# A change to a kernel

A Trainium2 kernel in Tile for eight cores. Each change is traced through the code before it is run; then its result is given, and at the end why.

## The inputs

From the reference program:

~~~python
kernel_name = 'mk_prb_d2_jaxref_r8_9c1601'
~~~

The reference program's inputs, by name, type and shape, before any split over the cores:

~~~text
L0_attn_hidden_states: bfloat16 [2, 1024, 256]
L0_attn_q_w: bfloat16 [256, 256]
L0_attn_q_b: bfloat16 [256]
L0_attn_k_w: bfloat16 [256, 256]
L0_attn_k_b: bfloat16 [256]
L0_attn_v_w: bfloat16 [256, 256]
L0_attn_v_b: bfloat16 [256]
L0_attn_o_w: bfloat16 [256, 256]
L0_attn_o_b: bfloat16 [256]
L0_ffn_W_up: bfloat16 [1024, 256]
L0_ffn_W_gate: bfloat16 [1024, 256]
L0_ffn_W_down: bfloat16 [256, 1024]
L1_attn_q_w: bfloat16 [256, 256]
L1_attn_k_w: bfloat16 [256, 256]
L1_attn_v_w: bfloat16 [256, 256]
L1_attn_q_b: bfloat16 [256]
L1_attn_k_b: bfloat16 [256]
L1_attn_v_b: bfloat16 [256]
L1_attn_out_w: bfloat16 [256, 256]
L1_attn_out_b: bfloat16 [256]
L1_ffn_SU_ug: bfloat16 [256]
L1_ffn_SU_dp: bfloat16 [1024]
L1_ffn_Wscale_ug: bfloat16 [2048]
L1_ffn_Wscale_dp: bfloat16 [256]
L1_ffn_W_up: bfloat16 [1024, 256]
L1_ffn_W_gate: bfloat16 [1024, 256]
L1_ffn_W_down: bfloat16 [256, 1024]
~~~

## The kernel

This version passes the check below.

~~~python
import ml_dtypes
import numpy as np
from concourse import mybir
import concourse.bass as bass
AF = mybir.ActivationFunctionType
OP = mybir.AluOpType
AX = mybir.AxisListType
BF = mybir.dt.bfloat16
F32 = mybir.dt.float32
ALL = ("core_a", "core_b", "hbm")
GROUPS = [list(range(8))]
def input_shard_spec():
    spec = {"L0_attn_hidden_states": ("core_a", ("core_b", "hbm"), None)}
    for n in ("L0_attn_q_w", "L0_attn_k_w", "L0_attn_v_w", "L0_attn_o_w",
              "L1_attn_q_w", "L1_attn_k_w", "L1_attn_v_w", "L1_attn_out_w",
              "L0_ffn_W_up", "L0_ffn_W_gate",
              "L1_ffn_W_up", "L1_ffn_W_gate", "L1_ffn_W_down"):
        spec[n] = (ALL, None)
    spec["L0_ffn_W_down"] = (None, ALL)
    spec["L1_ffn_Wscale_dp"] = (ALL,)
    return spec
def _hadamard(n):
    h = np.ones((1, 1), np.float32)
    while h.shape[0] < n:
        h = np.block([[h, h], [h, -h]])
    return h.astype(np.float32)
def kernel(tc, ins, outs):
    nc = tc.nc
    V, S, G, PE, SP = nc.vector, nc.scalar, nc.gpsimd, nc.tensor, nc.sync
    out = outs[0]
    of = out[:, :, :].flatten_outer_dims()
    p = np.arange(128)
    h128 = _hadamard(128)
    eye = np.eye(128, dtype=np.float32)
    blk = (p[:, None] // 16 == p[None, :] // 16).astype(np.float32)
    cst_a = nc.inline_tensor(np.concatenate([eye, -eye], 1).astype(ml_dtypes.bfloat16), name="cst_a")
    rep = ((p[:, None] % 32 == 16) & (p[:, None] // 32 == p[None, :] // 32)).astype(np.float32)
    cst_b = nc.inline_tensor(np.concatenate([blk, h128, -h128, rep], 1).astype(ml_dtypes.bfloat16), name="cst_b")
    inv = 1.0 / 10000.0 ** (np.arange(0, 16, 2, dtype=np.float32) / 16)
    ang = np.arange(1024, dtype=np.float32)[None, :] * inv[p % 8][:, None].astype(np.float32)
    sgn = np.where(p % 16 < 8, -1.0, 1.0)[:, None]
    rope = np.zeros((128, 4, 2, 256), np.float32)
    rope[:, :, 0, :] = np.cos(ang).reshape(128, 4, 256)
    rope[:, :, 1, :] = (np.sin(ang) * sgn).reshape(128, 4, 256)
    rope_d = nc.inline_tensor(rope.transpose(1, 0, 2, 3).copy(), name="rope_tab")
    ET = mybir.EngineType
    with tc.sbuf_pool(name="sb", bufs=1) as sb, \
            tc.manual_schedule(engines={ET.PE, ET.Activation, ET.DVE, ET.Pool, ET.SP}):
        def T(shape, dt, name):
            return sb.tile(shape, dt, name=name)
        def mm(o, l, r, first, last=False):
            PE.matmul(o, lhsT=l, rhs=r, start=first, stop=last, skip_group_check=True)
        def fl(ap):
            return ap.rearrange("p a b -> p (a b)")
        LQ, LK, SHIFT = 745.0, 330.0, 45.0
        gshape = {"efl": [128, 8, 6], "ekr": [128, 8, 512], "easum": [128, 8, 3], "e0": [128, 8, 8, 32], "e2u": [128, 8, 256], "e2g": [128, 8, 256],
                  "ekv": [128, 8, 34], "e2b": [128, 8, 256], "e1": [128, 12, 8, 32], "e3a": [128, 8, 512], "ek0": [128, 8, 256],
                  "ev": [128, 8, 512], "ek1": [128, 8, 256], "e3b": [128, 8, 256], "fin0": [128, 8, 256],
                  "fin1": [128, 8, 256], "fin2": [128, 8, 256]}
        gat = {n: T(sh, F32 if n in ("easum", "ekv", "efl") else BF, n) for n, sh in gshape.items()}
        cctx = tc.collective(replica_groups=GROUPS, shared_outs=[t[:] for t in gat.values()], sems=len(gat))
        cc = cctx.__enter__()
        gsem = dict(zip(gat, cc.sems))
        def bcast(n, src, pat="R p f -> S p R f", dst=None):
            dst = gat[n][:] if dst is None else dst
            cc.remote_dma_broadcast_einops(dst, src, remote_sem=gsem[n], repeat=pat)
            cc.wait_inc(gsem[n], 16, acquire=[dst])
        u0 = T([128, 3, 256], BF, "u0")
        SP.dma_start(out=u0[:, 0, :], in_=ins["L0_ffn_W_up"][:, :])
        SP.dma_start(out=u0[:, 1, :], in_=ins["L0_ffn_W_gate"][:, :])
        SP.dma_start(out=u0[:, 2, :].rearrange("p (t e) -> p t e", t=2),
                     in_=ins["L0_ffn_W_down"][:, :].rearrange("(t p) e -> p t e", p=128))
        ca = T([128, 256], BF, "ca")
        SP.dma_start(out=ca[:], in_=cst_a[:, :])
        wn0 = T([128, 256], BF, "wn0")
        x = T([128, 2, 256], BF, "x")
        SP.dma_start(out=x[:], in_=ins["L0_attn_hidden_states"][0, :, :].rearrange("(t p) d -> p t d", p=128))
        for i, n in enumerate(("q", "k", "v", "o")):
            (SP, SP, G, G)[i].dma_start(out=wn0[32 * i:32 * i + 32, :], in_=ins[f"L0_attn_{n}_w"][:, :])
        cbm = T([128, 512], BF, "cbm")
        ident, nident = ca[:, 0:128], ca[:, 128:256]
        mask, had, nhad = cbm[:, 0:128], cbm[:, 128:256], cbm[:, 256:384]
        rowb = T([128, 8, 256], BF, "rowb")
        V.memset(rowb[:], 0.0)
        rows = {}
        for i, n in enumerate(("L0_attn_k_b", "L0_attn_v_b", "L0_attn_q_b", "L0_attn_o_b", "L1_attn_k_b",
                               "L1_attn_v_b", "L1_attn_q_b", "L1_attn_out_b")):
            rows[n] = rowb[:, i, :]
        def row_dma(n):
            SP.dma_start(out=rows[n][0:1, :], in_=ins[n][:].unsqueeze(0))
        for n in ("L0_attn_k_b", "L0_attn_v_b", "L0_attn_q_b"):
            row_dma(n)
        wn1 = T([128, 256], BF, "wn1")
        for i, n in enumerate(("q", "k", "v", "out")):
            SP.dma_start(out=wn1[32 * i:32 * i + 32, :], in_=ins[f"L1_attn_{n}_w"][:, :])
        u1 = T([128, 2, 256], BF, "u1")
        brA = T([12, 128], BF, "brA")
        SP.dma_start(out=cbm[:], in_=cst_b[:, :])
        SP.dma_start(out=brA[2:4, :], in_=ins["L1_ffn_SU_ug"][:].rearrange("(t p) -> t p", t=2))
        SP.dma_start(out=brA[4:12, :], in_=ins["L1_ffn_SU_dp"][:].rearrange("(t p) -> t p", t=8))
        SP.dma_start(out=u1[:, 0, :], in_=ins["L1_ffn_W_up"][:, :])
        SP.dma_start(out=u1[:, 1, :], in_=ins["L1_ffn_W_gate"][:, :])
        for n in ("L0_attn_o_b", "L1_attn_k_b", "L1_attn_q_b", "L1_attn_v_b"):
            row_dma(n)
        pid_sp = SP.partition_id()
        cs = T([128, 2, 256], F32, "cs")
        pos = SP.snap(pid_sp % 4)
        SP.dma_start(out=cs[:].unsqueeze(0).rearrange("a p b c -> p a b c"),
                     in_=rope_d[bass.ds(pos, 1), :, :, :].rearrange("a p b c -> p a b c"))
        d1 = T([32, 1024], BF, "d1")
        SP.dma_start(out=d1[:], in_=ins["L1_ffn_W_down"][:, :])
        dsc = T([32, 1], BF, "dsc")
        SP.dma_start(out=dsc[:], in_=ins["L1_ffn_Wscale_dp"][:].unsqueeze(1))
        row_dma("L1_attn_out_b")
        wrm = T([128, 512], BF, "wrm")
        V.memset(wrm[:], 0.0)
        ones = T([128, 256], BF, "ones")
        V.memset(ones[:], 0.0)
        V.memset(ones[0:1, :], 1.0)
        rsw = T([128, 2, 256], BF, "rsw")
        V.memset(rsw[:], 0.0)
        onesf = T([128, 128], F32, "onesf")
        V.memset(onesf[:], 1.0)
        pwr = T([128, 2], F32, "pwr")
        V.memset(pwr[:], -0.5)
        epsc = T([128, 1], F32, "epsc")
        V.memset(epsc[:], 1e-6)
        shift = T([128, 1], F32, "shift")
        V.memset(shift[:], -SHIFT)
        tiny = T([128, 256], BF, "tiny")
        G.memset(tiny[:], 1e-36)
        va = T([128, 2, 2, 130], BF, "va")
        V.memset(va[:, :, :, 128:130], 1.0)
        pid_v = V.partition_id()
        b4 = V.snap((pid_v // 4) * 4)
        b41 = V.snap((pid_v // 4) * 4 + 1)
        dum = T([128, 1], F32, "dum")
        S.activation(dum[:], epsc[:], AF.Exp)
        psa = tc.psum_pool(name="psa", bufs=1)
        pa = psa.__enter__()
        nps = [0]
        def PS(bank, shape, dt, name):
            nps[0] += 1
            return pa.tile(shape, dt, name=name, tag=f"p{nps[0]}", bufs=1, offset=2048 * bank)
        def warm(n, cols=512, bank=7):
            w = PS(bank, [128, 512], F32, "w")
            for _ in range(n):
                mm(w[:, 0:cols], wrm[:, 0:128], wrm[:, 0:cols], True, True)
        asum = T([128, 3], F32, "asum")
        ajunk = T([128, 3, 256], BF, "ajunk")
        for i in range(3):
            S.activation(ajunk[:, i, :], u0[:, i, :], AF.Abs, accum_out=asum[:, i:i + 1])
        easum = gat["easum"]
        bcast("easum", asum[:])
        ln = {}
        def ln_stat(src, tag, t):
            if t == 0:
                ln[tag] = (T([128, 2, 2], F32, f"mv{tag}"), T([128, 2], F32, f"ve{tag}"), T([128, 2], F32, f"rs{tag}"))
            mv, ve, rs = ln[tag]
            st = T([128, 6], F32, f"st{tag}{t}")
            V.bn_stats(out=st[:], in_=src[t])
            V.bn_aggr(out=mv[:, t, :], in_=st[:])
            V.tensor_scalar(ve[:, t:t + 1], mv[:, t, 1:2], 1e-5, None, OP.add)
            G.tensor_tensor(rs[:, t:t + 1], ve[:, t:t + 1], pwr[:, 0:1], OP.pow)
        def ln_apply(src, tag, mid=None):
            mv, _, rs = ln[tag]
            xn = T([128, 2, 256], BF, f"xn{tag}")
            xt = T([128, 2, 256], BF, f"xt{tag}")
            pt = [PS((3, 4)[kt], [128, 2, 128], BF, f"pt{tag}{kt}") for kt in range(2)]
            for t in range(2):
                V.tensor_scalar(xn[:, t, :], src[t], mv[:, t, 0:1], rs[:, t:t + 1], OP.subtract, OP.mult)
                for kt in range(2):
                    PE.transpose(pt[kt][:, t, :], xn[:, t, 128 * kt:128 * kt + 128], ident)
                if t == 0 and mid:
                    mid()
            S.copy(xt[:, 0, :], fl(pt[0][:]))
            V.tensor_copy(xt[:, 1, :], fl(pt[1][:]))
            return xt
        xs = [x[:, t, :] for t in range(2)]
        warm(6)
        pw0 = PS(0, [128, 2, 128], BF, "pw0")
        for kt in range(2):
            PE.transpose(pw0[:, kt, :], wn0[:, 128 * kt:128 * kt + 128], ident)
        wt0 = T([128, 256], BF, "wt0")
        S.copy(wt0[:], fl(pw0[:]))
        e0 = gat["e0"]
        bcast("e0", wt0[:].rearrange("p (a c) -> p a c", c=32), "R p a c -> S p a R c")
        e0v = e0[:].rearrange("p (k m) r c -> p k m (r c)", k=2)
        ln_stat(xs, "0", 0)
        ln_stat(xs, "0", 1)
        warm(1)
        pas = PS(1, [128, 24], F32, "pas")
        mm(pas[:], onesf[:], fl(easum[:]), True, True)
        warm(5)
        tsum = T([128, 3], F32, "tsum")
        V.tensor_reduce(tsum[:], pas[:].rearrange("p (r c) -> p c r", c=3), AX.X, OP.add)
        scl = T([128, 3], F32, "scl")
        V.tensor_scalar(scl[:], tsum[:], 1.0 / 262144.0, 1e-8, OP.mult, OP.add)
        thr = T([128, 2, 3], F32, "thr")
        V.tensor_scalar(thr[:, 0, :], scl[:], 0.5, None, OP.mult)
        V.tensor_scalar(thr[:, 1, :], scl[:], -0.5, None, OP.mult)
        hs0 = thr[:, 0, 0:1]
        tq = T([128, 3, 2, 256], BF, "tq")
        wt2 = T([128, 3, 256], BF, "wt2")
        qps = {}
        def quant_a(i, bank):
            V.tensor_scalar(tq[:, i, 0, :], u0[:, i, :], thr[:, 0, i:i + 1], None, OP.is_gt)
            V.tensor_scalar(tq[:, i, 1, :], u0[:, i, :], thr[:, 1, i:i + 1], None, OP.is_lt)
            pw2 = qps[i] = PS(bank, [128, 2, 128], F32, "pw2")
            for h in range(2):
                mm(pw2[:, h, :], tq[:, i, 0, 128 * h:128 * h + 128], ident, h == 0)
                mm(pw2[:, h, :], tq[:, i, 1, 128 * h:128 * h + 128], nident, False, True)
        def quant_b(i):
            S.copy(wt2[:, i, :], fl(qps[i][:]))
            if i < 2:
                bcast(("e2u", "e2g")[i], wt2[:, i, :])
        quant_a(0, 2)
        quant_b(0)
        xt0 = ln_apply(xs, "0")
        e2 = [gat["e2u"][:].rearrange("p r (k c) -> p r k c", k=2), gat["e2g"][:].rearrange("p r (k c) -> p r k c", k=2)]
        e2b = gat["e2b"]
        h0 = T([128, 8, 256], BF, "h0")
        th = T([128, 4, 512], BF, "th")
        ta = T([128, 4, 512], BF, "ta")
        gg = T([128, 4, 512], BF, "gg")
        def ffn0_mm(i, fp, bank):
            pf = PS(bank, [128, 2, 256], F32, "pf")
            for f in range(2):
                for kt in range(2):
                    mm(pf[:, f, :], e2[i][:, 2 * fp + f, kt, :], xt0[:, kt, :], kt == 0 and f == 0, kt == 1)
            return pf
        ups = {}
        def ffn0_up(fp, bank):
            pf = ffn0_mm(0, fp, bank)
            S.activation(th[:, fp, :], fl(pf[:]), AF.Tanh, scale=hs0)
            ups[fp] = pf
        def ffn0_ta(fp):
            V.scalar_tensor_tensor(ta[:, fp, :], th[:, fp, :], 1.0, fl(ups[fp][:]), OP.add, OP.mult)
        def ffn0_gate_a(fp, bank):
            pf = ffn0_mm(1, fp, bank)
            S.activation(gg[:, fp, :], fl(pf[:]), AF.Copy, scale=cprod[:])
        def ffn0_gate_b(fp):
            V.tensor_tensor(fl(h0[:, 2 * fp:2 * fp + 2, :]), ta[:, fp, :], gg[:, fp, :], OP.mult)
        pk = [PS((1, 7)[t], [128, 256], F32, f"pk{t}") for t in range(2)]
        pv0 = PS(3, [128, 2, 256], F32, "pv0")
        mk = T([128, 2, 256], F32, "mk")
        kp = T([128, 2, 256], BF, "kp")
        for t in range(2):
            mm(pk[t][:], ones[:, 0:128], rows["L0_attn_k_b"], True)
            for kt in range(2):
                mm(pk[t][:], xt0[:, kt, 128 * t:128 * t + 128], e0v[:, kt, 1, :], False, kt == 1)
            S.activation(mk[:, t, :], pk[t][:], AF.Relu, scale=-1.0)
        quant_a(1, 5)
        quant_b(1)
        quant_a(2, 6)
        for t in range(2):
            mm(pv0[:, t, :], ones[:, 0:128], rows["L0_attn_v_b"], t == 0)
            for kt in range(2):
                mm(pv0[:, t, :], xt0[:, kt, 128 * t:128 * t + 128], e0v[:, kt, 2, :], False, kt == 1)
        for t in range(2):
            S.activation(mk[:, t, :], mk[:, t, :], AF.Exp, scale=-1.0)
            V.scalar_tensor_tensor(kp[:, t, :], pk[t][:], 0.0, mk[:, t, :], OP.max, OP.add)
        S.copy(va[:, :, :, 0:128], pv0[:].rearrange("p t (m c) -> p t m c", m=2))
        quant_b(2)
        par = T([128, 2], F32, "par")
        pm = mask.rearrange("p (a b) -> p a b", b=32)
        for e in range(2):
            V.tensor_reduce(par[:, e:e + 1], pm[:, :, 16 * e:16 * e + 1].rearrange("p a b -> p (a b)"), AX.X, OP.max)
        pid_g = G.partition_id()
        wsc = ins["L1_ffn_Wscale_ug"][:].rearrange("(a r p) -> a r p", a=2, r=8)
        G.dma_start(out=brA[0:2, :].unsqueeze(1), in_=wsc[:, bass.ds(pid_g, 1), :])
        cprod = T([128, 1], F32, "cprod")
        ffn0_up(0, 2)
        ffn0_up(1, 0)
        G.tensor_scalar(cprod[:], scl[:, 0:1], scl[:, 1:2], scl[:, 2:3], OP.mult, OP.mult)
        G.tensor_scalar(cprod[:], cprod[:], 0.5, None, OP.mult)
        pw1 = PS(3, [128, 2, 128], BF, "pw1")
        for kt in range(2):
            PE.transpose(pw1[:, kt, :], wn1[:, 128 * kt:128 * kt + 128], ident)
        wt1 = T([128, 2, 192], BF, "wt1")
        S.copy(wt1[:, :, 0:128], pw1[:])
        wsrc = pw1[:, :, 0:64].rearrange("p k (g a d) -> p k g a d", a=2, d=8)
        wsv = wt1[:, :, 128:192].rearrange("p k (g a d) -> p k g a d", a=2, d=8)
        for a in range(2):
            S.copy(wsv[:, :, :, a, :], wsrc[:, :, :, 1 - a, :])
        pc = PS(1, [128, 2, 130], F32, "pc")
        for t in range(2):
            for m in range(2):
                mm(pc[:, m, :], kp[:, t, 128 * m:128 * m + 128], va[:, t, m, :], m == 0 and t == 0, t == 1)
        kvm = T([128, 2, 128], F32, "kvm")
        V.tensor_tensor(kvm[:], pc[:, :, 0:128], mask.unsqueeze(1).to_broadcast([128, 2, 128]), OP.mult)
        kvs = T([128, 2, 17], F32, "kvs")
        V.tensor_copy(kvs[:, :, 16:17], pc[:, :, 128:129])
        V.tensor_reduce(kvs[:, :, 0:16], kvm[:].rearrange("p m (h e) -> p m e h", h=8), AX.X, OP.add)
        ekv = gat["ekv"]
        bcast("ekv", fl(kvs[:]))
        bcast("e2b", wt2[:, 2, :])
        e1 = gat["e1"]
        e1v = e1[:].rearrange("p (k m) r c -> p k m (r c)", k=2)
        bcast("e1", wt1[:].rearrange("p a (m c) -> p (a m) c", c=32), "R p a c -> S p a R c")
        ffn0_ta(0)
        warm(1, 512, 6)
        ffn0_ta(1)
        pq = PS(4, [128, 2, 256], F32, "pq")
        for m in range(2):
            mm(pq[:, m, :], rows["L0_attn_q_b"][:, 128 * m:128 * m + 128], ones[:, :], m == 0)
            for kt in range(2):
                mm(pq[:, m, :], e0v[:, kt, 0, 128 * m:128 * m + 128], xt0[:, kt, :], False, kt == 1)
        mq = T([128, 2, 256], F32, "mq")
        rq = T([128, 2, 256], F32, "rq")
        qp = T([128, 2, 256], BF, "qp")
        S.activation(mq[:], pq[:], AF.Relu, scale=-1.0)
        warm(1, 256, 6)
        ffn0_up(2, 5)
        S.activation(mq[:], mq[:], AF.Exp, scale=-1.0)
        S.activation(rq[:], pq[:], AF.Relu)
        G.tensor_tensor(fl(qp[:]), fl(rq[:]), fl(mq[:]), OP.add)
        warm(1, 512, 6)
        ffn0_ta(2)
        ffn0_up(3, 3)
        warm(1, 512, 6)
        pcb = PS(7, [128, 12], BF, "pcb")
        PE.transpose(pcb[:], brA[:], ident[0:12, 0:12])
        cb = T([128, 12], F32, "cb")
        S.copy(cb[:], pcb[:])
        su_ug, su_dp = cb[:, 2:4], cb[:, 4:12]
        du = T([128, 2, 128], BF, "du")
        for i in range(2):
            G.tensor_scalar(du[:, i, :], ident, cb[:, i:i + 1], (1.0 / 32.0, 1.0 / 16.0)[i], OP.mult, OP.mult)
        dscf = T([32, 1], F32, "dscf")
        G.tensor_scalar(dscf[:], dsc[:], 1.0 / 32.0, None, OP.mult)
        dd = T([32, 32], BF, "dd")
        G.tensor_scalar(dd[:], ident[0:32, 0:32], dscf[:], None, OP.mult)
        for i, n in enumerate(("L1_attn_k_b", "L1_attn_q_b")):
            for a in range(2):
                G.tensor_copy(rsw[0:1, i, :].rearrange("p (g a d) -> p g a d", a=2, d=8)[:, :, a, :],
                              rows[n][0:1, :].rearrange("p (g a d) -> p g a d", a=2, d=8)[:, :, 1 - a, :])
        ffn0_gate_a(0, 2)
        ffn0_gate_a(1, 0)
        ffn0_gate_a(2, 5)
        y0 = [PS((6, 7)[t], [128, 256], F32, f"y0{t}") for t in range(2)]
        for t in range(2):
            mm(y0[t][:], ones[:, 0:128], rows["L0_attn_o_b"], True)
            mm(y0[t][:], ident, x[:, t, :], False)
        def ffn0_down(fs, ts=(0, 1)):
            for f in fs:
                for t in ts:
                    mm(y0[t][:], h0[:, f, 128 * t:128 * t + 128], e2b[:, f, :], False, f == 7)
        kvt = T([128, 34], F32, "kvt")
        V.tensor_reduce(kvt[:], ekv[:, bass.ds(b4, 4), :].rearrange("p r f -> p f r"), AX.X, OP.add)
        kbd = T([128, 2, 8, 17], BF, "kbd")
        V.tensor_tensor(kbd[:], mask.rearrange("p (h e) -> p h e", h=8)[:, :, 0].unsqueeze(1).unsqueeze(3).to_broadcast([128, 2, 8, 17]),
                        kvt[:].rearrange("p (m f) -> p m f", m=2).unsqueeze(2).to_broadcast([128, 2, 8, 17]), OP.mult)
        ffn0_ta(3)
        ffn0_gate_b(0)
        an = T([128, 2, 256], BF, "an")
        rz0 = T([128, 2, 16], F32, "rz0")
        pn = []
        for t in range(2):
            pn.append(PS((1, 4)[t], [128, 16, 17], F32, f"pn{t}"))
            for m in range(2):
                mm(pn[t][:, 8 * m:8 * m + 8, :], qp[:, m, 128 * t:128 * t + 128], kbd[:, m, :, :], m == 0, True)
        ffn0_gate_a(3, 3)
        for t in range(2):
            V.tensor_scalar(rz0[:, t, :], pn[t][:, :, 16], 1e-6, None, OP.add)
        ffn0_gate_b(1)
        for t in range(2):
            V.reciprocal(rz0[:, t, :], rz0[:, t, :])
        for t in range(2):
            V.tensor_tensor(an[:, t, :].rearrange("p (h e) -> p h e", h=16), pn[t][:, :, 0:16],
                            rz0[:, t, :].unsqueeze(2).to_broadcast([128, 16, 16]), OP.mult)
        ffn0_down(range(2))
        pu1 = PS(0, [128, 4, 128], F32, "pu1")
        for i in range(2):
            for kt in range(2):
                mm(pu1[:, 2 * i + kt, :], u1[:, i, 128 * kt:128 * kt + 128], du[:, i, :], i == 0 and kt == 0, True)
        ut = T([128, 4, 128], BF, "ut")
        S.copy(ut[:], pu1[:])
        utv = ut[:].rearrange("p (i k) c -> p i k c", i=2)
        ffn0_down(range(2, 4))
        pat = PS(1, [128, 2, 256], BF, "pat")
        for t in range(2):
            for m in range(2):
                PE.transpose(pat[:, m, 128 * t:128 * t + 128], an[:, t, 128 * m:128 * m + 128], ident)
        ffn0_gate_b(2)
        ffn0_gate_b(3)
        at0 = T([128, 2, 256], BF, "at0")
        V.tensor_copy(at0[:], pat[:])
        ffn0_down(range(4, 6))
        for t in range(2):
            ffn0_down(range(6, 8), (t,))
            for m in range(2):
                mm(y0[t][:], at0[:, m, 128 * t:128 * t + 128], e0v[:, m, 3, :], False, m == 1)
        pd1 = PS(5, [128, 8, 32], F32, "pd1")
        for t in range(8):
            mm(pd1[:, t, :], d1[:, 128 * t:128 * t + 128], dd[:], t == 0, True)
        dt_ = T([128, 256], BF, "dt_")
        S.copy(dt_[:], fl(pd1[:]))
        ph1 = PS(2, [128, 2, 2, 128], F32, "ph1")
        for k2 in range(2):
            for kt in range(2):
                mm(ph1[:, :, k2, :], nhad if (k2 == 1 and kt == 1) else had, utv[:, :, kt, :], k2 == 0 and kt == 0, kt == 1)
        wt3 = T([128, 2, 2, 128], BF, "wt3")
        for k2 in range(2):
            S.activation(wt3[:, :, k2, :], ph1[:, :, k2, :], AF.Copy, scale=su_ug[:, k2:k2 + 1])
        e3a = gat["e3a"]
        e3av = e3a[:].rearrange("p r (i k c) -> p r i k c", i=2, k=2)
        ys = [y0[t][:] for t in range(2)]
        ln_stat(ys, "1", 0)
        ln_stat(ys, "1", 1)
        bcast("e3a", wt3[:].rearrange("p a b c -> p (a b c)"))
        vb = T([128, 8, 16, 32], BF, "vb")
        G.memset(vb[:, :, :, 16:32], 0.0)
        G.memset(vb[:, :, :, 16:17], 1.0)
        warm(2, 512, 0)
        wa = T([128, 256], F32, "wa")
        def down_first():
            warm(1, 512, 0)
            ph2 = PS(0, [128, 256], F32, "ph2")
            mm(ph2[:], had, dt_[:], True, True)
            S.copy(wa[:], ph2[:])
            proj_b(pq0, 0, "L1_attn_q_b", 0)
        x1 = T([128, 2, 256], F32, "x1")
        def half(pp, j):
            return pp[j][:] if isinstance(pp, list) else pp[:, j, :]
        def proj_b(pp, mi, n, m):
            bs = (rows[n], rsw[:, 1 - mi, :])
            for j in range(2):
                mm(half(pp, j), bs[j][:, 128 * m:128 * m + 128], ones[:, :], j == 0 or isinstance(pp, list))
        def proj(pp, mi, m):
            for j, mm_ in enumerate((mi, mi + 4)):
                for kt in range(2):
                    mm(half(pp, j), e1v[:, kt, mm_, 128 * m:128 * m + 128], xt1[:, kt, :], False, kt == 1)
        pk0 = [PS((5, 1)[j], [128, 256], F32, f"pk0{j}") for j in range(2)]
        pq0 = PS(2, [128, 2, 256], F32, "pq0")
        proj_b(pk0, 1, "L1_attn_k_b", 0)
        xt1 = ln_apply(ys, "1", down_first)
        kT = T([128, 2, 256], BF, "kT")
        qT = T([128, 2, 256], BF, "qT")
        ek = [gat["ek0"], gat["ek1"]]
        ev = gat["ev"]
        def rope_a(pp):
            ra = sb.tile([128, 2, 256], F32, name="ra", tag="ra", bufs=2)
            V.tensor_tensor(ra[:], pp[:], cs[:], OP.mult)
            return ra
        def ropes(dst, pp, m):
            ra = sb.tile([128, 2, 256], F32, name="ra", tag="ra", bufs=2)
            if isinstance(pp, list):
                for j in range(2):
                    V.tensor_tensor(ra[:, j, :], pp[j][:], cs[:, j, :], OP.mult)
            else:
                V.tensor_tensor(ra[:], pp[:], cs[:], OP.mult)
            V.tensor_tensor(dst[:, m, :], ra[:, 0, :], ra[:, 1, :], OP.add)
        sq = T([128, 2, 2, 256], BF, "sq")
        kg = T([128, 2, 256], BF, "kg")
        def norms(m, i, bank):
            n2 = PS(bank, [128, 256], F32, "n2")
            mm(n2[:], mask, sq[:, m, i, :], True, True)
            return n2
        def kgate(m, bank):
            n2 = norms(m, 0, bank)
            V.scalar_tensor_tensor(kg[:, m, :], n2[:], LK, kT[:, m, :], OP.is_le, OP.mult)
            return n2
        qm = T([128, 2, 2, 2, 128], BF, "qm")
        plim = T([128, 2], F32, "plim")
        for e in range(2):
            G.tensor_scalar(plim[:, e:e + 1], par[:, e:e + 1], LQ + 1.0, -1.0, OP.mult, OP.add)
        def qsquare(m):
            V.tensor_tensor(sq[:, m, 1, :], qT[:, m, :], qT[:, m, :], OP.mult)
        def qmask(m, n2):
            for e in range(2):
                V.scalar_tensor_tensor(qm[:, m, :, e, :], n2[:].rearrange("p (t c) -> p t c", t=2), plim[:, e:e + 1],
                                       qT[:, m, :].rearrange("p (t c) -> p t c", t=2), OP.is_le, OP.mult)
        for t in range(2):
            mm(y0[t][:], ones[:, 0:128], rows["L1_attn_out_b"], False)
        proj(pk0, 1, 0)
        ropes(kT, pk0, 0)
        S.activation(sq[:, 0, 0, :], pk0[0][:], AF.Square)
        proj(pq0, 0, 0)
        S.activation(sq[:, 0, 1, :], pq0[:, 0, :], AF.Square)
        kgate(0, 3)
        bcast("ek0", kg[:, 0, :])
        pv = PS(1, [128, 2, 256], F32, "pv")
        for t in range(2):
            mm(pv[:, t, :], ones[:, 0:128], rows["L1_attn_v_b"], t == 0)
            for kt in range(2):
                mm(pv[:, t, :], xt1[:, kt, 128 * t:128 * t + 128], e1v[:, kt, 2, :], False, kt == 1)
        vn = T([128, 2, 256], BF, "vn")
        n2q = norms(0, 1, 4)
        S.copy(vn[:], pv[:])
        for t in range(2):
            S.copy(x1[:, t, :], y0[t][:])
        bcast("ev", fl(vn[:]))
        wt4 = T([128, 8, 32], BF, "wt4")
        def down_second():
            wb = T([128, 256], F32, "wb")
            src, dst = wa, wb
            for g in (1, 2, 4):
                sv = src[:].rearrange("p (a b c) -> p a b c", b=2, c=32 * g)
                dv = dst[:].rearrange("p (a b c) -> p a b c", b=2, c=32 * g)
                G.tensor_tensor(dv[:, :, 0, :], sv[:, :, 0, :], sv[:, :, 1, :], OP.add)
                G.tensor_tensor(dv[:, :, 1, :], sv[:, :, 0, :], sv[:, :, 1, :], OP.subtract)
                src, dst = dst, src
            G.tensor_tensor(wt4[:], src[:].rearrange("p (t c) -> p t c", t=8),
                            su_dp.unsqueeze(2).to_broadcast([128, 8, 32]), OP.mult)
        down_second()
        pk1 = PS(0, [128, 2, 256], F32, "pk1")
        proj_b(pk1, 1, "L1_attn_k_b", 1)
        proj(pk1, 1, 1)
        ropes(qT, pq0, 0)
        qmask(0, n2q)
        rk1 = rope_a(pk1)
        h1 = T([128, 8, 256], BF, "h1")
        th1 = T([128, 8, 256], BF, "th1")
        gt1 = T([128, 8, 256], BF, "gt1")
        pgs = {}
        def ffn1_gate(h, bank):
            pf = PS(bank, [128, 2, 256], F32, "pg")
            for f in range(2):
                for kt in range(2):
                    mm(pf[:, f, :], e3av[:, 2 * h + f, 1, kt, :], xt1[:, kt, :], kt == 0 and f == 0, kt == 1)
            S.activation(fl(th1[:, 2 * h:2 * h + 2, :]), fl(pf[:]), AF.Tanh, scale=0.5)
            pgs[h] = pf
        def ffn1_silu(h):
            V.scalar_tensor_tensor(fl(gt1[:, 2 * h:2 * h + 2, :]), fl(th1[:, 2 * h:2 * h + 2, :]), 1.0, fl(pgs[h][:]), OP.add, OP.mult)
        kb = [(T([128, 1, 2, 128], BF, f"kba{m}"), T([128, 3, 2, 128], BF, f"kbb{m}")) for m in range(2)]
        def kcopy(m):
            V.tensor_copy(kb[m][0][:].rearrange("p r t c -> p r (t c)"), ek[m][:, bass.ds(b4, 1), :])
            V.tensor_copy(kb[m][1][:].rearrange("p r t c -> p r (t c)"), ek[m][:, bass.ds(b41, 3), :])
        def vcopy():
            for t in range(2):
                V.tensor_copy(vb[:].rearrange("p (r t) h c -> p r t h c", t=2)[:, :, t, :, 0:16],
                              ev[:, bass.ds(b4, 4), 256 * t:256 * t + 256].rearrange("p r (h c) -> p r h c", h=16))
        for g in (1, 2, 3, 0):
            ffn1_gate(g, 4 + g)
        kcopy(0)
        for g in (1, 2, 3, 0):
            ffn1_silu(g)
        y1 = None
        pus = [None] * 4
        def ffn1_up(u):
            f, kt = u // 2, u % 2
            h = f // 2
            if u % 4 == 0:
                pus[h] = PS((7, 6)[h % 2], [128, 2, 256], F32, "pu")
            mm(pus[h][:, f % 2, :], e3av[:, f, 0, kt, :], xt1[:, kt, :], u % 4 == 0, kt == 1)
            if u % 4 == 3:
                V.tensor_tensor(h1[:, 2 * h:2 * h + 2, :], gt1[:, 2 * h:2 * h + 2, :], pus[h][:], OP.mult)
        e3b = gat["e3b"]
        e3bv = e3b[:].rearrange("p r (t c) -> p r t c", t=8)
        def ffn1_down(i):
            nonlocal y1
            if i == 0:
                y1 = PS(6, [128, 2, 256], F32, "y1")
            t, f = i // 8, i % 8
            mm(y1[:, t, :], h1[:, f, 128 * t:128 * t + 128], e3bv[:, :, f, :], i == 0)
        pq1 = [None]
        def q1(j):
            if j == 0:
                pq1[0] = PS(5, [128, 2, 256], F32, "pq1")
            bs = (rows["L1_attn_q_b"], rsw[:, 1, :])
            mm(pq1[0][:, j, :], bs[j][:, 128:256], ones[:, :], j == 0)
            for kt in range(2):
                mm(pq1[0][:, j, :], e1v[:, kt, 4 * j, 128:256], xt1[:, kt, :], False, kt == 1)
            if j == 1:
                ropes(qT, pq1[0], 1)
                qsquare(1)
        gat_e = gat["efl"]
        flg = T([128, 1], mybir.dt.int32, "flg")
        safe = T([128, 1], F32, "safe")
        mx = T([128, 6], F32, "mx")
        fmx = T([128, 4], F32, "fmx")
        limt = T([128, 2, 2], F32, "limt")
        G.memset(limt[:, :, 0], LK)
        G.memset(limt[:, :, 1], LQ)
        bad = T([128, 5], BF, "bad")
        G.memset(bad[:], 0.0)
        kbar = T([128, 2], F32, "kbar")
        kbm = T([128, 2, 8], BF, "kbm")
        mn = T([8, 1], F32, "mn")
        cnt = T([128, 1], F32, "cnt")
        wop = T([128, 4, 256], BF, "wop")
        G.memset(wop[:], 0.0)
        wopv = wop[:].rearrange("p (m j) e -> p m j e", m=2)
        for jp in range(2):
            for c in range(4):
                h16 = 16 * (4 * jp + c)
                SP.dma_start(out=wopv[32 * c:32 * c + 16, :, jp, :], in_=e1v[h16:h16 + 16, :, 3, :])
        all1 = T([128, 128], BF, "all1")
        G.memset(all1[:], 1.0)
        hm = T([128, 8], F32, "hm")
        G.tensor_copy(hm[:], mask.rearrange("p (h e) -> p h e", h=8)[:, :, 0])
        def peak():
            n2 = PS(6, [128, 2, 256], F32, "n2p")
            mm(fl(n2[:]), mask, fl(sq[:, 0, :, :]), True, True)
            n2k.append(n2)
        def spread():
            V.tensor_reduce(mx[:, 4:6], kT[:], AX.X, OP.add)
            bcast("efl", mx[:])
            bcast("ekr", fl(kT[:]))
        def flags_a():
            V.tensor_reduce(fmx[:], gat_e[:, :, 0:4].rearrange("p r c -> p c r"), AX.X, OP.max)
            V.tensor_tensor(bad[:, 0:4], fmx[:], fl(limt[:]), OP.is_gt)
            V.tensor_reduce(kbar[:], gat_e[:, bass.ds(b4, 4), 4:6].rearrange("p r c -> p c r"), AX.X, OP.add)
            V.tensor_tensor(kbm[:], hm[:].unsqueeze(1).to_broadcast([128, 2, 8]),
                            kbar[:].unsqueeze(2).to_broadcast([128, 2, 8]), OP.mult)
        def flags_b():
            pm = PS(4, [8, 2, 256], F32, "pm")
            for m in range(2):
                mm(pm[:, m, :], kbm[:, m, :], qT[:, m, :], m == 0, True)
            V.tensor_reduce(mn[:], fl(pm[:]), AX.X, OP.min)
            V.tensor_scalar(bad[0:8, 4:5], mn[:], (SHIFT - 79.0) * 4.0 * 1024.0, None, OP.is_lt)
        def flags_c():
            pb = PS(4, [128, 5], F32, "pb")
            mm(pb[:], all1[:], bad[:], True, True)
            V.tensor_reduce(cnt[:], pb[:], AX.X, OP.add)
            V.tensor_scalar(safe[:], cnt[:], 0.5, None, OP.is_lt)
            V.tensor_scalar(flg[:], cnt[:], 0.5, None, OP.is_gt)
        reg = None
        def exact_flag():
            nonlocal reg
            reg = nc.values_load(flg[0:1, 0:1], min_val=0, max_val=1,
                                 skip_runtime_bounds_check_because="a flag, 0 or 1")
        def exact():
            with tc.If(reg > 0):
                kbu = T([128, 2, 1024], BF, "kbu")
                ekr = gat["ekr"][:].rearrange("p r (m c) -> p r m c", m=2)
                for m in range(2):
                    V.tensor_copy(kbu[:, m, :].rearrange("p (r c) -> p r c", r=4), ekr[:, bass.ds(b4, 4), m, :])
                oall = T([128, 32, 16], BF, "oall")
                with tc.For_i(0, 32) as i:
                    exact_head(kbu, oall, i)
                pt = PS(7, [128, 2, 256], BF, "ptx")
                for b in range(4):
                    PE.transpose(pt[:, b // 2, 128 * (b % 2):128 * (b % 2) + 128], fl(oall[:, 8 * b:8 * b + 8, :]), ident)
                ats = T([128, 2, 256], BF, "ats")
                V.tensor_copy(ats[:], pt[:])
                for t in range(2):
                    for m in range(2):
                        mm(y1[:, t, :], ats[:, m, 128 * t:128 * t + 128], e1v[:, m, 3, :], False)
        def exact_head(kbu, oall, i):
            h, mt, m = i % 8, i // 8, i // 16
            qh = sb.tile([128, 128], BF, name="qh", tag="qh")
            V.tensor_scalar(qh[:], fl(qT[:])[:, bass.ds(mt * 128, 128)], hm[:, bass.ds(h, 1)], None, OP.mult)
            ps = PS(0, [128, 1024], F32, "sx")
            for j in range(2):
                mm(ps[:, 512 * j:512 * j + 512], qh[:], kbu[:, bass.ds(m, 1), 512 * j:512 * j + 512].rearrange("p a c -> p (a c)"), True, True)
            nm = sb.tile([128, 2], F32, name="nm", tag="nm")
            V.tensor_reduce(nm[:, 0:1], ps[:], AX.X, OP.max)
            V.tensor_scalar(nm[:, 1:2], nm[:, 0:1], -0.25, None, OP.mult)
            px = sb.tile([128, 1024], BF, name="px", tag="px")
            S.activation(px[:], ps[:], AF.Exp, scale=0.25, bias=nm[:, 1:2])
            pt = PS(2, [128, 8, 128], BF, "ptp")
            for b in range(8):
                PE.transpose(pt[:, b, :], px[:, 128 * b:128 * b + 128], ident)
            pts = sb.tile([128, 8, 128], BF, name="pts", tag="pts")
            V.tensor_copy(pts[:], pt[:])
            o = PS(3, [128, 32], F32, "ox")
            for b in range(8):
                mm(o[:], pts[:, b, :], vb[:, b, bass.ds(h + m * 8, 1), :].rearrange("p a c -> p (a c)"), b == 0, b == 7)
            rz = sb.tile([128, 1], F32, name="rzx", tag="rzx")
            V.reciprocal(rz[:], o[:, 16:17])
            V.tensor_scalar(oall[:, bass.ds(i, 1), :], o[:, 0:16].unsqueeze(1), rz[:], None, OP.mult)
        tiles = ((0, 128), (128, 64), (192, 64))
        chunks = [(ti, m, jp, kc) for ti in range(3) for m in range(2) for jp in range(2) for kc in range((4, 2, 2)[ti])]
        prs = [None] * 32
        po, ost = {}, {}
        onek = T([128, 32], BF, "onek")
        G.memset(onek[:], 1.0)
        def scores(ci):
            ti, m, jp, kc = chunks[ci]
            q0, qw = tiles[ti]
            nk = 256 // qw
            s = PS(2 * (ci % 2), [128, 2, nk, 2 * qw], F32, "s")
            for kk in range(nk):
                b = kc * nk + kk
                for j in range(2):
                    r0 = 32 * (2 * jp + j)
                    mm(s[:, j, kk, :], kb[m][min(b // 2, 1)][r0:r0 + 32, max(b // 2 - 1, 0), b % 2, :],
                       qm[r0:r0 + 32, m, q0 // 128, :, q0 % 128:q0 % 128 + qw], kk == 0, True)
            prs[ci] = sb.tile([128, 2, nk, 2, qw], BF, name="pr", tag="pr", bufs=7)
            S.activation(prs[ci][:].rearrange("p a b c d -> p (a b c d)"),
                         s[:].rearrange("p a b c -> p (a b c)"), AF.Exp, scale=0.25, bias=-SHIFT)
        def values(ci):
            ti, m, jp, kc = chunks[ci]
            qw = tiles[ti][1]
            nk = 256 // qw
            if ti < 2:
                if jp == 0 and kc == 0:
                    po[ti, m] = PS(4 + m, [128, 2, qw], F32, "po")
                o, z = po[ti, m][:, jp, :], None
            else:
                if kc == 0 and (m == 1 or jp == 0):
                    po[ti, m, jp] = PS((4, 4, 5, 7)[2 * m + jp], [128, 2, 2 - m, qw], F32, "po2")
                t = po[ti, m, 0 if m == 0 else jp]
                o, z = t[:, 0, jp * (1 - m), :], t[:, 1, jp * (1 - m), :]
            fresh = ti < 2 and kc == 0 and jp == 0
            if ti == 2 and kc == 0 and (jp == 0 or m == 1):
                n = 2 * (2 - m) * qw
                mm(t[:].rearrange("p a b c -> p (a b c)"), ones[:, 0:128], tiny[:, 0:n], True)
            for kk in range(nk):
                b = kc * nk + kk
                last = b == 7
                for j in range(2):
                    for e in range(2):
                        c = 2 * j + e
                        mm(o[32 * c:32 * c + 32, :], vb[:, b, 8 * m + 4 * jp + c, :], prs[ci][:, j, kk, e, :],
                           fresh and kk == 0, last)
                if z is not None and m == 1:
                    for j in range(2):
                        for e in range(2):
                            c = 2 * j + e
                            mm(z[32 * c:32 * c + 32, :], onek[:], prs[ci][:, j, kk, e, :], False, last)
        def norm_a(ti, m):
            o = T([128, 2, tiles[ti][1]], BF, f"oT{ti}{m}")
            V.tensor_copy(o[:], po[ti, m][:])
            ost[ti, m] = o
        def norm_b(ti, m):
            qw = tiles[ti][1]
            pt = PS(4 + m, [qw, 2, 4, 32], BF, "pto")
            for g in range(2):
                PE.transpose(pt[:, g, :, :].rearrange("p a b -> p (a b)"), ost[ti, m][:, g, :], ident)
            rz = T([qw, 2, 4], F32, f"rz{ti}{m}")
            V.tensor_scalar(rz[:], pt[:, :, :, 16], 1e-36, None, OP.max)
            V.reciprocal(rz[:], rz[:])
            on = T([qw, 2, 4, 16], BF, f"on{ti}{m}")
            V.scalar_tensor_tensor(on[:], pt[:, :, :, 0:16], safe[0:qw, :], rz[:].unsqueeze(3).to_broadcast([qw, 2, 4, 16]),
                                   OP.mult, OP.mult)
            ost[ti, m] = on
        def norm_c(ti, m):
            qw = tiles[ti][1]
            pt = PS(4 + m, [128, qw], BF, "ptc")
            PE.transpose(pt[:], ost[ti, m][:].rearrange("p a b c -> p (a b c)"), ident[0:qw, 0:qw])
            ot = T([128, qw], BF, f"ot{ti}{m}")
            V.tensor_copy(ot[:], pt[:])
            ost[ti, m] = ot
        def yrows(ti):
            q0, qw = tiles[ti]
            return slice(q0 % 128, q0 % 128 + qw), q0 // 128
        def norm_d(ti, m):
            r, t = yrows(ti)
            mm(y1[r, t, :], ost[ti, m][:], e1v[:, m, 3, :], False, m == 1)
        def z_copy(jp):
            ob = T([128, 64], BF, f"ob{jp}")
            V.tensor_copy(ob[:], po[2, 0, 0][:, 0, jp, :])
            ost[2, 0, jp] = ob
        def z_spread(jp):
            mm(po[2, 0, 0][:, 1, jp, :], cbm[:, 384:512], ost[2, 0, jp][:], False)
        def norm_z(m, jp):
            t, i = (po[2, 0, 0], jp) if m == 0 else (po[2, 1, jp], 0)
            rz = T([128, 64], F32, f"rzz{m}{jp}")
            V.reciprocal(rz[:], t[:, 1, i, :])
            at = T([128, 64], BF, f"at{m}{jp}")
            V.scalar_tensor_tensor(at[:], t[:, 0, i, :], safe[:], rz[:], OP.mult, OP.mult)
            ost[2, m, jp] = at
        def norm_y(m, jp):
            r, t = yrows(2)
            mm(y1[r, t, :], ost[2, m, jp][:], wop[:, 2 * m + jp, :], False, m == 1 and jp == 1)
        def store(ti):
            r, t = yrows(ti)
            qw = tiles[ti][1]
            res = T([128, 256], BF, f"res{ti}")
            V.tensor_tensor(res[r, :], y1[r, t, :], x1[r, t, :], OP.add)
            f = gat[f"fin{ti}"]
            bcast(f"fin{ti}", res[r, :], dst=f[r, :, :])
            SP.dma_start(out=of.rearrange("(r t p) d -> t p r d", t=256 // qw, p=qw)[tiles[ti][0] // qw], in_=f[r, :, :])
        side = {i: [] for i in range(34)}
        def kadd():
            V.tensor_tensor(kT[:, 1, :], rk1[:, 0, :], rk1[:, 1, :], OP.add)
            V.tensor_tensor(sq[:, 1, 0, :], kT[:, 1, :], kT[:, 1, :], OP.mult)
        side[1].append(kadd)
        n2k = []
        def k1():
            n2k.append(kgate(1, 7))
            bcast("ek1", kg[:, 1, :])
            bcast("e3b", fl(wt4[:]))
        def q1m():
            n2 = norms(1, 1, 5)
            qmask(1, n2)
            V.tensor_reduce(mx[:, 2:3], n2k[1][:], AX.X, OP.max)
            kcopy(1)
            V.tensor_reduce(mx[:, 0:2], n2k[0][:], AX.X, OP.max)
            V.tensor_reduce(mx[:, 3:4], n2[:], AX.X, OP.max)
            spread()
        side[1].append(lambda: q1(0))
        side[3].append(k1)
        side[5].append(q1m)
        side[2].append(lambda: q1(1))
        for u in range(16):
            side[(7, 7, 7, 9, 9, 9, 11, 11, 11, 13, 13, 15, 15, 15, 17, 17)[u]].append(lambda u=u: ffn1_up(u))
        for i in range(16):
            side[(19, 19, 19, 21, 21, 21, 23, 23, 23, 25, 25, 27, 27, 27, 29, 29)[i]].append(lambda i=i: ffn1_down(i))
        for c0, ti, m in ((10, 0, 0), (18, 0, 1), (22, 1, 0), (26, 1, 1)):
            for d, fn in ((0, norm_a), (6 if c0 == 10 else 1, norm_b), (7 if c0 == 10 else 3 - ti, norm_c)):
                side[c0 + d].append(lambda fn=fn, ti=ti, m=m: fn(ti, m))
        side[3].insert(0, peak)
        side[11].append(flags_a)
        side[13].insert(0, flags_b)
        side[15].insert(0, flags_c)
        side[16].append(exact_flag)
        side[21].insert(0, exact)
        side[25] += [lambda: norm_d(0, 0), lambda: norm_d(0, 1), lambda: store(0)]
        side[29] += [lambda: norm_d(1, 0), lambda: norm_d(1, 1), lambda: store(1)]
        side[28].append(lambda: z_copy(0))
        side[29] += [lambda: z_spread(0), lambda: norm_z(0, 0)]
        side[30].append(lambda: z_copy(1))
        done = 0
        for ci in range(32):
            scores(ci)
            if ci == 1:
                vcopy()
            if (ci % 2 == 0 and ci >= 4) or ci == 31:
                while done < (31 if ci == 31 else ci - 1):
                    values(done)
                    if done == 29:
                        z_spread(1)
                        norm_z(0, 1)
                        norm_z(1, 0)
                    done += 1
            if ci in (0, 2, 5):
                warm((2, 0, 1, 1, 1, 1)[ci], (384, 384, 384, 0, 0, 256)[ci], (3, 6, 6, 6, 6, 5)[ci])
            for fn in side[ci]:
                fn()
        values(31)
        norm_y(0, 0)
        norm_y(0, 1)
        norm_y(1, 0)
        norm_z(1, 1)
        norm_y(1, 1)
        store(2)
        psa.__exit__(None, None, None)
        cctx.__exit__(None, None, None)
~~~

## The check

Each version is built for the chip and then run in the instruction-level simulator with its race detector on. The run must end, and the outputs must be finite and agree with the reference within bounds. A version can fail by a data race, a semaphore race, a deadlock, NaN or inf, wrong values, a read of memory that it has not written, or a refusal by the build. The simulator fills memory that was never written with NaN and refuses most reads of bytes that still belong to an earlier tile. Tile gives a tile its slot at its first write; tiles of one tag take their slots in the order in which the code first writes them, while other ready work may be reordered; a deadlock over slots is found when the kernel is built.

## Change 1, to the kernel above

~~~diff
--- before.py
+++ after.py
@@ -453,13 +453,19 @@
             V.tensor_tensor(dst[:, m, :], ra[:, 0, :], ra[:, 1, :], OP.add)
         sq = T([128, 2, 2, 256], BF, "sq")
         kg = T([128, 2, 256], BF, "kg")
+        pair = []
         def norms(m, i, bank):
-            n2 = PS(bank, [128, 256], F32, "n2")
-            mm(n2[:], mask, sq[:, m, i, :], True, True)
+            if m == 0:
+                n2 = PS(bank, [128, 256], F32, "n2")[:]
+            else:
+                if i == 0:
+                    pair.append(PS(bank, [128, 2, 256], F32, "n2"))
+                n2 = pair[0][:, i, :]
+            mm(n2, mask, sq[:, m, i, :], m == 0 or i == 0, True)
             return n2
         def kgate(m, bank):
             n2 = norms(m, 0, bank)
-            V.scalar_tensor_tensor(kg[:, m, :], n2[:], LK, kT[:, m, :], OP.is_le, OP.mult)
+            V.scalar_tensor_tensor(kg[:, m, :], n2, LK, kT[:, m, :], OP.is_le, OP.mult)
             return n2
         qm = T([128, 2, 2, 2, 128], BF, "qm")
         plim = T([128, 2], F32, "plim")
@@ -469,7 +475,7 @@
             V.tensor_tensor(sq[:, m, 1, :], qT[:, m, :], qT[:, m, :], OP.mult)
         def qmask(m, n2):
             for e in range(2):
-                V.scalar_tensor_tensor(qm[:, m, :, e, :], n2[:].rearrange("p (t c) -> p t c", t=2), plim[:, e:e + 1],
+                V.scalar_tensor_tensor(qm[:, m, :, e, :], n2.rearrange("p (t c) -> p t c", t=2), plim[:, e:e + 1],
                                        qT[:, m, :].rearrange("p (t c) -> p t c", t=2), OP.is_le, OP.mult)
         for t in range(2):
             mm(y0[t][:], ones[:, 0:128], rows["L1_attn_out_b"], False)
@@ -552,7 +558,7 @@
             nonlocal y1
             if i == 0:
                 y1 = PS(6, [128, 2, 256], F32, "y1")
-            t, f = i // 8, i % 8
+            t, f = 1 - i // 8, i % 8
             mm(y1[:, t, :], h1[:, f, 128 * t:128 * t + 128], e3bv[:, :, f, :], i == 0)
         pq1 = [None]
         def q1(j):
@@ -662,7 +668,8 @@
             V.reciprocal(rz[:], o[:, 16:17])
             V.tensor_scalar(oall[:, bass.ds(i, 1), :], o[:, 0:16].unsqueeze(1), rz[:], None, OP.mult)
         tiles = ((0, 128), (128, 64), (192, 64))
-        chunks = [(ti, m, jp, kc) for ti in range(3) for m in range(2) for jp in range(2) for kc in range((4, 2, 2)[ti])]
+        chunks = [(ti, m, jp, kc) for ti, m in ((1, 0), (0, 0), (1, 1), (0, 1), (2, 0), (2, 1))
+                  for jp in range(2) for kc in range((4, 2, 2)[ti])]
         prs = [None] * 32
         po, ost = {}, {}
         onek = T([128, 32], BF, "onek")
@@ -687,7 +694,7 @@
             nk = 256 // qw
             if ti < 2:
                 if jp == 0 and kc == 0:
-                    po[ti, m] = PS(4 + m, [128, 2, qw], F32, "po")
+                    po[ti, m] = PS((5, 4)[ti], [128, 2, qw], F32, "po")
                 o, z = po[ti, m][:, jp, :], None
             else:
                 if kc == 0 and (m == 1 or jp == 0):
@@ -717,7 +724,7 @@
             ost[ti, m] = o
         def norm_b(ti, m):
             qw = tiles[ti][1]
-            pt = PS(4 + m, [qw, 2, 4, 32], BF, "pto")
+            pt = PS(7, [qw, 2, 4, 32], BF, "pto")
             for g in range(2):
                 PE.transpose(pt[:, g, :, :].rearrange("p a b -> p (a b)"), ost[ti, m][:, g, :], ident)
             rz = T([qw, 2, 4], F32, f"rz{ti}{m}")
@@ -729,7 +736,7 @@
             ost[ti, m] = on
         def norm_c(ti, m):
             qw = tiles[ti][1]
-            pt = PS(4 + m, [128, qw], BF, "ptc")
+            pt = PS(7, [128, qw], BF, "ptc")
             PE.transpose(pt[:], ost[ti, m][:].rearrange("p a b c -> p (a b c)"), ident[0:qw, 0:qw])
             ot = T([128, qw], BF, f"ot{ti}{m}")
             V.tensor_copy(ot[:], pt[:])
@@ -775,12 +782,12 @@
             bcast("ek1", kg[:, 1, :])
             bcast("e3b", fl(wt4[:]))
         def q1m():
-            n2 = norms(1, 1, 5)
+            n2 = norms(1, 1, 7)
             qmask(1, n2)
-            V.tensor_reduce(mx[:, 2:3], n2k[1][:], AX.X, OP.max)
+            V.tensor_reduce(mx[:, 2:3], n2k[1], AX.X, OP.max)
             kcopy(1)
             V.tensor_reduce(mx[:, 0:2], n2k[0][:], AX.X, OP.max)
-            V.tensor_reduce(mx[:, 3:4], n2[:], AX.X, OP.max)
+            V.tensor_reduce(mx[:, 3:4], n2, AX.X, OP.max)
             spread()
         side[1].append(lambda: q1(0))
         side[3].append(k1)
@@ -790,17 +797,17 @@
             side[(7, 7, 7, 9, 9, 9, 11, 11, 11, 13, 13, 15, 15, 15, 17, 17)[u]].append(lambda u=u: ffn1_up(u))
         for i in range(16):
             side[(19, 19, 19, 21, 21, 21, 23, 23, 23, 25, 25, 27, 27, 27, 29, 29)[i]].append(lambda i=i: ffn1_down(i))
-        for c0, ti, m in ((10, 0, 0), (18, 0, 1), (22, 1, 0), (26, 1, 1)):
-            for d, fn in ((0, norm_a), (6 if c0 == 10 else 1, norm_b), (7 if c0 == 10 else 3 - ti, norm_c)):
-                side[c0 + d].append(lambda fn=fn, ti=ti, m=m: fn(ti, m))
+        for ti, m, slots in ((1, 0, (6, 16, 17)), (0, 0, (14, 18, 19)), (1, 1, (18, 20, 21)), (0, 1, (26, 27, 28))):
+            for slot, fn in zip(slots, (norm_a, norm_b, norm_c)):
+                side[slot].append(lambda fn=fn, ti=ti, m=m: fn(ti, m))
         side[3].insert(0, peak)
         side[11].append(flags_a)
         side[13].insert(0, flags_b)
         side[15].insert(0, flags_c)
         side[16].append(exact_flag)
         side[21].insert(0, exact)
-        side[25] += [lambda: norm_d(0, 0), lambda: norm_d(0, 1), lambda: store(0)]
-        side[29] += [lambda: norm_d(1, 0), lambda: norm_d(1, 1), lambda: store(1)]
+        side[25] += [lambda: norm_d(1, 0), lambda: norm_d(1, 1), lambda: store(1)]
+        side[29] += [lambda: norm_d(0, 0), lambda: norm_d(0, 1), lambda: store(0)]
         side[28].append(lambda: z_copy(0))
         side[29] += [lambda: z_spread(0), lambda: norm_z(0, 0)]
         side[30].append(lambda: z_copy(1))
~~~

### Trace

1. The diff, hunk by hunk.
- `norms`: for m=1, both norms share one PSUM tile `pair[0]` [128,2,256] F32. The second matmul has start False. `kgate` and `qmask` take an AP.
- `ffn1_down`: `t = 1 - i // 8`, so the t=1 half of `y1` (bank 6) comes first.
- `chunks`: the order of (ti, m) becomes (1,0), (0,0), (1,1), (0,1), (2,0), (2,1).
- `values`: `po` for ti<2 sits in bank `(5, 4)[ti]`.
- `norm_b` and `norm_c`: `pt` moves to bank 7.
- `q1m`: `norms(1, 1, 7)`, with reads of `n2k[1]` and `n2` as APs.
- Side slots of norm_a/b/c are listed anew. The `norm_d`/`store` calls for ti=0 and ti=1 trade places.

2. The chunk numbers. (1,0) has 2·2 = 4 chunks, 0-3. (0,0) has 8, 4-11. (1,1) is 12-15, (0,1) is 16-23, (2,0) is 24-27 and (2,1) is 28-31. The total is 32, which matches `prs` and the special index 29, still (2,1,0,1).

3. When values run. `while done < ci - 1` at even ci≥4 gives: ci=4 runs 0,1,2; ci=6 runs 3,4; ci=8 runs 5,6; ci=10 runs 7,8; ci=12 runs 9,10; ci=14 runs 11,12; ci=16 runs 13,14; ci=18 runs 15,16; ci=26 runs 23,24; ci=30 runs 27,28; ci=31 runs 29,30. The lag is unchanged, so the seven `pr` slots serve as before.

4. The pair tile. `norms(1,0)` in side 3 writes columns 0-255 of bank 7 with start True, which clears the written bits of the whole bank on all quadrants, as the Trainium skill's PSUM page states. `norms(1,1)` in side 5 writes columns 256-511 with start False, finds clear bits and overwrites. Does another bank 7 tile cut in? `ffn1_gate(3, 7)` is read by `ffn1_silu(3)` before the loop, and `pus[0]` opens bank 7 only in side 7, after `q1m` has read both halves in side 5. The returned APs fit `mx[:, 2:3]` and `mx[:, 3:4]`, and `n2k[0]` is still the `peak` tile, appended first in side 3. This closes.

5. `y1`. i=0 has start True on t=1; the downs of the t=0 half start at i=8 (side 23) with start False, onto cleared bits where the branch of `exact` is not taken. `store(1)` in side 25 needs t=1 downs i=0..7. These run in sides 19, 21 and 23, so they are complete. `norm_c(1,1)` is in side 21, before `norm_d(1,1)` in 25. `store(0)` in side 29 follows downs 14 and 15, which are earlier in the same list, and `norm_c(0,1)` in 28. `yrows(2)` still uses rows 64-127 of t=1. The half order is sound.

6. Bank 7 for `pto`/`ptc`. `pus[2]` covers u=8..11, sides 11 to 15, and its reader comes at u=11. `norm_b(1,0)` is in side 16. The later users are at 17, 18, 19, 20, 21, 27 and 28. `exact` is first in side 21 and takes `ptx` in bank 7 after the bank 7 tile of side 20 has been read. `po2` for (2,1,1) takes bank 7 at values(30), ci=31. No live overlap.

7. Bank 5. `pq1` ends in side 2. `warm` at ci=5 uses bank 5. Is a `po` already there? `po[1,0]` is `(5, 4)[1]` = bank 4, and `po[0,0]` in bank 5 opens with values(4) at ci=6. So the warm tile is finished. `po[0,0]` ends with values(11) at ci=14 and `norm_a(0,0)` in side 14. `po[0,1]` runs from values(16) at ci=18 to values(23) at ci=26, with `norm_a` in side 26. (2,1,0) opens at values(28), ci=30. Closed.

8. Bank 4. `po[1,0]` opens at values(0), ci=4, and ends with values(3) at ci=6 and `norm_a(1,0)` in side 6. `flags_b` in side 13 makes `pm = PS(4, ...)`, which V reads at once, so bank 4 is free again. `po[1,1]` opens at values(12), which step 3 puts at ci=14. It stays in use through values(13), (14) at ci=16, values(15) at ci=18 and `norm_a(1,1)` in side 18.

9. What else writes bank 4 between ci=14 and 18? `side[15].insert(0, flags_c)` still runs `pb = PS(4, [128, 5], F32, "pb")` and `mm(pb[:], all1[:], bad[:], True, True)`. Before the change, `po[0,0]` had been copied out by side 10 and the next bank 4 accumulator opened at values(16), ci=18, so 13 and 15 fell in a gap. Now ci=15 lies inside the life of `po[1,1]`.

10. Following it. `pb` is a tile at offset 2048·4, the same bytes where `po[1,1]` begins. Its first write needs `po[1,1]` released. The release depends on every accessor, among them the matmuls of values(13..15) and the copy in `norm_a(1,1)`. Those matmuls stand after the `pb` matmul on PE, and `tc.manual_schedule` names PE, so code order holds there. `pb` waits for `po[1,1]`, whose later matmuls wait behind `pb`. `norm_b(1,0)` also needs `safe`, which comes from `pb`. No separate tag helps, since the bytes are fixed by the offset. This is a cycle in the slots.

11. Were the overlap let through instead, start True of `pb` would clear the written bits of bank 4 in all four quadrants. values(13) would then overwrite the partial sum of values(12), and the first columns would hold `pb`. The result would be wrong values, or a refused read of `po[1,1]`. Neither would pass.

12. Remaining bank 4 use: (2,0) opens at values(24), ci=26, long after side 18. `safe` is written in side 15, before its first reader in 16. Nothing else is found.

13. Weighing. The collision of `flags_c` with the live `po[1,1]` is fixed by the code order and holds on every schedule. The ordinary form is a wait for a release that can never come, found when the kernel is built. Wrong values or a stale read come second, only if the allocator does not hold the tile back. The forecast is a deadlock.

Verdict before the run: it deadlocks (chance of passing: 4 in 100).

### Result

The version deadlocked.

~~~text
concourse.bass_interp.DeadlockException: Deadlock detected!
Tile pb_1056 (needed by I-1057, InstMatmult from kernel.py::52) is waiting for a slot of tag 'p83' of pool 'psa' (bufs=1); live tiles on the bytes of that tag's free slots: po_1026.
If tiles on the same bytes must be live at the same time, give one of them other bytes, for example with offset= or a larger ring window.
Core 0, ins I-1058, InstTensorReduce from kernel.py::622 deadlocked waiting for instruction I-1057, InstMatmult from kernel.py::52 to complete in instruction I-1058
Core 0, ins I-1059, InstTensorScalarPtr from kernel.py::623 deadlocked waiting for instruction I-1058, InstTensorReduce from kernel.py::622 to complete in instruction I-1059
Core 0, ins I-1060, InstTensorScalarPtr from kernel.py::624 deadlocked waiting for instruction I-1058, InstTensorReduce from kernel.py::622 to complete in instruction I-1060
Core 0, ins I-1060, InstTensorScalarPtr from kernel.py::624 deadlocked waiting for instruction I-1059, InstTensorScalarPtr from kernel.py::623 to start in instruction I-1060
Core 0, ins I-1061, InstMatmult from kernel.py::52 deadlocked waiting for instruction I-1057, InstMatmult from kernel.py::52 to start in instruction I-1061
Core 0, ins I-1062, InstTensorTensor from kernel.py::554 deadlocked waiting for instruction I-1061, InstMatmult from kernel.py::52 to complete in instruction I-1062
Core 0, ins I-1062, InstTensorTensor from kernel.py::554 deadlocked waiting for instruction I-1060, InstTensorScalarPtr from kernel.py::624 to start in instruction I-1062
Core 0, ins I-1064, InstMatmult from kernel.py::52 deadlocked waiting for instruction I-1061, InstMatmult from kernel.py::52 to start in instruction I-1064
Core 0, ins I-1067, InstMatmult from kernel.py::52 deadlock
~~~

## Trying a fix

Steps 8 to 10 found it: tile pb_1056, of flags_c in side 15, waits for bytes held by po_1026, which is po[1,1] in bank 4. A repair needs a bank idle there: bank 6 lies between pus[1], read in side 11, and pus[3], opened later in side 15.

~~~diff
--- before.py
+++ after.py
@@ -618,5 +618,5 @@
             V.tensor_scalar(bad[0:8, 4:5], mn[:], (SHIFT - 79.0) * 4.0 * 1024.0, None, OP.is_lt)
         def flags_c():
-            pb = PS(4, [128, 5], F32, "pb")
+            pb = PS(6, [128, 5], F32, "pb")
             mm(pb[:], all1[:], bad[:], True, True)
             V.tensor_reduce(cnt[:], pb[:], AX.X, OP.add)
~~~

With pb in bank 6, its matmul waits only for the finished pus[1]. The reduce into cnt releases it before u=12 opens pus[3] there, and y1 follows in side 19. Bank 7 would not do, since pus[2] is read only at u=11. The pm tile in side 13 precedes po[1,1] and may stay. The remaining risk is a second fault, hidden by the build's stop, in the reordered accumulators; their recount shows none. Chance of passing: 88 in 100.

The patched version passed the check.

The run confirms that moving `pb` to bank 6 removes the deadlock and shows no second fault behind it on the paths that it executed; the patched version was not run on a chip. The patch cures the fault. The forecast's "waits only for the finished pus[1]" is too narrow, since the matmul also waits for `bad`. The price is that u=12 must wait for the reduce into `cnt`. Bank 5, idle from side 14 to ci=18, was another place.

## Why change 1 failed

The deciding rule is that tiles on the same bytes cannot be live together, and a later tile gets them only after the last use of the earlier one. With PE held to code order by `tc.manual_schedule`, that last use could not move ahead of the waiting matmul. Before the change a gap protected the line: (0,0) left bank 4 with `norm_a` in side 10, and its next tile there, `pto`, came in side 16.

On a chip. The build stops while the instructions are being ordered, so no program exists and nothing reaches a chip.

The trace in hindsight. The forecast of a deadlock was right. Step 9 decided it, and step 10 drew the cycle. The result settles the doubt left open in step 11: `pb` is held back, so the overlap is never let through and its wrong values never arise. That step is also inexact about the first five columns: the `pb` matmul would set their written bits again, so values(13) would add to `pb` there and overwrite only in the other columns that it writes. The placements in steps 4 to 8 showed no fault of their own, and the patched version keeps them all, with `pm` still in bank 4.

To carry over. When chunks are reordered or accumulators change PSUM banks under a manual schedule, recompute each accumulator's life from its first write to its last read, and test every fixed-bank tile in unchanged helper code, such as `pb`, against it.
